# A change to a kernel

A Trainium2 kernel in raw Bass. Each change is traced through the code before it is run; then its result is given, and at the end why.

## The inputs

From the reference program:

~~~python
kernel_name = 'mk_decoder_preln_d1_seqx_r8_e365d6'
~~~

The reference program's inputs, by name, type and shape:

~~~text
x: float32 [8, 128, 512]
ctx_4096: float32 [8, 128, 512]
L0_attn_Wq: float32 [512, 512]
L0_attn_Wk: float32 [128, 512]
L0_attn_Wv: float32 [128, 512]
L0_attn_Wo: float32 [512, 512]
L0_xattn_Wq: float32 [512, 4096]
L0_xattn_Wk: float32 [512, 512]
L0_xattn_Wv: float32 [512, 512]
L0_xattn_Wo: float32 [4096, 512]
L0_ffn_gate_w: float32 [512, 8]
L0_ffn_up_w: float32 [512, 1024]
L0_ffn_down_w: float32 [1024, 512]
L0_ffn_fc1_w: float32 [512, 256]
L0_ffn_fc2_w: float32 [256, 512]
L0_ffn_expert_w: float32 [256, 256]
L0_ffn_ln_gamma: float32 [512]
L0_ffn_ln_beta: float32 [512]
~~~

## The kernel

This version passes the check below. Parts that the changes do not touch are left out, as marked.

~~~python
from contextlib import ExitStack
import numpy as np
import concourse.bass as bass
from concourse import mybir
F32 = mybir.dt.float32
F32R = mybir.dt.float32r
ALU = mybir.AluOpType
ACT = mybir.ActivationFunctionType
AX = mybir.AxisListType
P = 128
NB = 8
D = 512
KC = D // P
EPS = 1e-5
SH, SKV, SD = 32, 8, 16
SG = SH // SKV
S_SCALE = 1.0 / float(np.sqrt(SD))
MASKED = -float(2.0 ** 126)
XH, XKV, XD = 32, 4, 128
XG = XH // XKV
KEYS = 2 * P
X_SCALE = 1.0 / float(np.sqrt(XD))
DUOS = NB * XG // 2
PB = XG // 2
INT, LAT, NE = 1024, 256, 8
IC, LC = INT // P, LAT // P
KB = 1024
def decoder_layer(nc, x, ctx, s_wq, s_wk, s_wv, s_wo, x_wq, x_wk, x_wv, x_wo, gate_w, up_w, down_w,
                  fc1_w, fc2_w, expert_w, gamma, beta, rope, out):
    with ExitStack() as stack:
        def sem(name):
            return stack.enter_context(nc.semaphore(name))
        at, cursor = {}, 16512
        for region, size in (("X", 16 * KB), ("XT", 32 * KB), ("WQ", 32 * KB), ("WO", 32 * KB),
                             ("Q", 32 * KB), ("O", 16 * KB), ("KV", 12 * KB), ("P", 8 * KB),
                             ("PT", 8 * KB), ("ST", 8 * KB), ("F", 9 * KB + 512), ("C", 2 * KB)):
            at[region] = cursor
            cursor += size
        def sb(name, region, kb, shape, dt=F32):
            return nc.alloc_sbuf_tensor_at(name, [P, *shape], dt, offset=at[region] + int(kb * KB))
        def f32(ap):
            return ap.bitcast(F32)
# ... lines 43 to 52 left out
        top8 = sb("top8", "C", 1.5625, [2, NE])
        route = sb("route", "C", 1.6875, [2])
        mv1 = sb("mv1", "C", 1.71875, [2])
        rstd1 = sb("rstd1", "C", 1.8125, [1])
        var1 = sb("var1", "C", 1.84375, [1])
        stats1 = sb("stats1", "C", 1.875, [6])
        XTh = sb("XTh", "XT", 0, [KC, NB * P], F32R)
        XTl = sb("XTl", "XT", 16, [KC, NB * P], F32R)
        SQh = sb("SQh", "WO", 0, [KC, D], F32R)
        SQl = sb("SQl", "WO", 8, [KC, D], F32R)
        SOh = sb("SOh", "WO", 16, [SG, D], F32R)
        SOl = sb("SOl", "WO", 24, [SG, D], F32R)
        XKh = sb("XKh", "Q", 0, [KC, D], F32R)
        XKl = sb("XKl", "Q", 8, [KC, D], F32R)
        XVh = sb("XVh", "Q", 16, [KC, D], F32R)
        XVl = sb("XVl", "Q", 24, [KC, D], F32R)
        SKVh = sb("SKVh", "KV", 0, [KC, 2 * P], F32R)
        SKVl = sb("SKVl", "KV", 4, [KC, 2 * P], F32R)
        xnTh = sb("xnTh", "KV", 8, [KC, P], F32R)
        xnTl = sb("xnTl", "KV", 10, [KC, P], F32R)
        KVst = sb("KVst", "O", 0, [XKV, 1024], F32R)
        Kbdh = sb("Kbdh", "WQ", 0, [KC, D], F32R)
        QTh = sb("QTh", "WQ", 8, [KC, P], F32R)
        KTh = sb("KTh", "WQ", 10, [KC, P], F32R)
        HTh = sb("HTh", "WQ", 12, [KC, KEYS], F32R)
        Kbdl = sb("Kbdl", "WQ", 16, [KC, D], F32R)
        QTl = sb("QTl", "WQ", 24, [KC, P], F32R)
        KTl = sb("KTl", "WQ", 26, [KC, P], F32R)
        HTl = sb("HTl", "WQ", 28, [KC, KEYS], F32R)
        Pa = sb("Pa", "P", 0, [3, D])
        cx = sb("cx", "P", 6, [D])
        PTah = sb("PTah", "PT", 0, [2, D], F32R)
        PTal = sb("PTal", "PT", 4, [2, D], F32R)
        xn = sb("xn", "ST", 0, [D])
        xn2 = sb("xn2", "ST", 2, [D])
        kr = sb("kr", "ST", 4, [D])
        mask_r = sb("mask_r", "ST", 6.5, [P], F32R)
        a_max = sb("a_max", "ST", 7, [SH])
        a_nb = sb("a_nb", "ST", 7.125, [SH])
        a_sum = sb("a_sum", "ST", 7.25, [SH])
        a_rec = sb("a_rec", "ST", 7.375, [SH])
        mask_f = sb("mask_f", "ST", 7.5, [P])
        VBW = P + SD
        Vbdh = sb("Vbdh", "F", 0, [SKV * VBW], F32R)
        Vbdl = sb("Vbdl", "F", 4.5, [SKV * VBW], F32R)
        OTh, OTl = PTah[:, 0, :], PTal[:, 0, :]
        temp_h = sb("temp_h", "XT", 0, [KC, NB * P])
        temp_l = sb("temp_l", "XT", 16, [KC, NB * P])
        last2, last1 = slice((NB - 2) * P, (NB - 1) * P), slice((NB - 1) * P, NB * P)
        rope_q1, rope_q2, q_rot = temp_h[:, :, last1], temp_l[:, :, last1], temp_l[:, :, last2]
        rope_k1, rope_k2 = temp_h[:, 0, last2], temp_h[:, 1, last2]
        q_first = sb("q_first", "PT", 0, [KC, P])
        rawQ = sb("rawQ", "O", 0, [KC, D])
        rawO = sb("rawO", "O", 8, [KC, D])
        rawOg = sb("rawOg", "XT", 0, [KC, D])
        rawKV = sb("rawKV", "P", 0, [2, D])
        rawXK = sb("rawXK", "XT", 8, [KC, D])
        rawXV = sb("rawXV", "XT", 16, [KC, D])
        WQh = sb("WQh", "WQ", 0, [XG, KC, P], F32R)
        WQl = sb("WQl", "WQ", 16, [XG, KC, P], F32R)
        WOh = sb("WOh", "WO", 0, [XG, D], F32R)
        WOl = sb("WOl", "WO", 16, [XG, D], F32R)
        Qh = sb("Qh", "Q", 0, [2, XG, KEYS], F32R)
        Ql = sb("Ql", "Q", 16, [2, XG, KEYS], F32R)
        Oh = sb("Oh", "O", 0, [2, XG, P], F32R)
        Ol = sb("Ol", "O", 8, [2, XG, P], F32R)
        KV = sb("KV", "KV", 0, [3, 1024], F32R)
        Pb = sb("Pb", "P", 0, [4, 2, KEYS])
        PTh = sb("PTh", "PT", 0, [2, D], F32R)
        PTl = sb("PTl", "PT", 4, [2, D], F32R)
        raw = sb("raw", "ST", 0, [4, D])
        raw_first = sb("raw_first", "WO", 0, [XG, D])
        b_max = sb("b_max", "F", 8, [4, 2])
        b_nb = sb("b_nb", "F", 8.0625, [4, 2])
        b_sum = sb("b_sum", "F", 8.125, [4, 2])
        b_rec = sb("b_rec", "F", 8.1875, [4, 2])
        UPh = sb("UPh", "WQ", 0, [KC, INT], F32R)
        UPl = sb("UPl", "WQ", 16, [KC, INT], F32R)
        DNh = sb("DNh", "XT", 0, [IC, D], F32R)
        DNl = sb("DNl", "XT", 16, [IC, D], F32R)
        F1h = sb("F1h", "Q", 0, [KC, LAT], F32R)
        F2h = sb("F2h", "Q", 4, [LC, D], F32R)
        HBh = sb("HBh", "Q", 8, [IC, KEYS], F32R)
        F1l = sb("F1l", "Q", 16, [KC, LAT], F32R)
        F2l = sb("F2l", "Q", 20, [LC, D], F32R)
        HBl = sb("HBl", "Q", 24, [IC, KEYS], F32R)
        EXh = sb("EXh", "KV", 8, [LC, LAT], F32R)
        EXl = sb("EXl", "KV", 10, [LC, LAT], F32R)
        xn3 = sb("xn3", "F", 0, [2, D])
        GTh = sb("GTh", "F", 4, [KC, P], F32R)
        GTl = sb("GTl", "F", 6, [KC, P], F32R)
        gate_raw = sb("gate_raw", "F", 8.5, [KC, NE])
        X3h = sb("X3h", "KV", 0, [KC, KEYS], F32R)
        X3l = sb("X3l", "KV", 4, [KC, KEYS], F32R)
        gam = sb("gam", "WO", 0, [D])
        bet = sb("bet", "WO", 2, [D])
        ysh = sb("ysh", "WO", 12, [2, D])
        yy = sb("yy", "WO", 16, [2, D])
        yo = sb("yo", "WO", 20, [2, D])
        xb = sb("xb", "WO", 24, [2, D])
        lgT = sb("lgT", "WO", 28, [KEYS])
        logits = sb("logits", "WO", 29.25, [2, NE])
        hr = sb("hr", "O", 0, [2, D])
        hq = sb("hq", "O", 4, [2, D])
        LTh = sb("LTh", "O", 8, [LC, KEYS], F32R)
        LTl = sb("LTl", "O", 10, [LC, KEYS], F32R)
        ETh = sb("ETh", "O", 12, [LC, KEYS], F32R)
        ETl = sb("ETl", "O", 14, [LC, KEYS], F32R)
        kv_scratch = nc.dram_tensor("kv_scratch", (XKV, NB, P, 1024), F32, kind="Internal").ap()
        bank = [stack.enter_context(nc.psum_tensor(f"bank{i}", [P, 512], F32)) for i in range(8)]
        def split3(pe, dst, lh, ll, rh, rl, start, stop):
            pe.matmul(dst, lh, rh, start=start, stop=False)
            pe.matmul(dst, lh, rl, start=False, stop=False)
            return pe.matmul(dst, ll, rh, start=False, stop=stop)
        ld_x0, ld_x, ld_q, ld_kv, ld_o, ld_xk, ld_xv, ld_rope, ld_cx, st_kv, st_xt = (sem(n) for n in (
            "ld_x0", "ld_x", "ld_q", "ld_kv", "ld_o", "ld_xk", "ld_xv", "ld_rope", "ld_cx", "st_kv", "st_xt"))
        g_const, g_rstd1, g_rstd, g_kbd, g_norm, g_xw = (sem(n) for n in (
            "g_const", "g_rstd1", "g_rstd", "g_kbd", "g_norm", "g_xw"))
        pe_w, pe_xn, pe_ht, pe_qkv, pe_kvp, pe_qk, pe_s, pe_pt, pe_pv, pe_wo = (sem(n) for n in (
            "pe_w", "pe_xn", "pe_ht", "pe_qkv", "pe_kvp", "pe_qk", "pe_s", "pe_pt", "pe_pv", "pe_wo"))
        a_w, a_xn, a_ht, a_v, a_kvp, a_qk, a_exp, a_pt, a_o = (sem(n) for n in (
            "a_w", "a_xn", "a_ht", "a_v", "a_kvp", "a_qk", "a_exp", "a_pt", "a_o"))
        a_wog, a_xw, v_xw = sem("a_wog"), sem("a_xw"), sem("v_xw")
        v_c, v_w, v_st, v_xn, v_xnl, v_htl, v_rt, v_qr, v_vl, v_kvl, v_qkl, v_kbd, v_mx, v_nb, \
            v_rec, v_ptl, v_ol, v_x2, v_st2, v_xn2 = (sem(n) for n in (
                "v_c", "v_w", "v_st", "v_xn", "v_xnl", "v_htl", "v_rt", "v_qr", "v_vl", "v_kvl",
                "v_qkl", "v_kbd", "v_mx", "v_nb", "v_rec", "v_ptl", "v_ol", "v_x2", "v_st2", "v_xn2"))
        b_ld_first = sem("b_ld_first")
        b_ld = [sem(f"b_ld{i}") for i in range(4)]
        b_kv = [sem(f"b_kv{i}") for i in range(3)]
        b_pe_q, b_pe_s, b_pe_pt, b_pe_pv, b_pe_wo = (sem(n) for n in (
            "b_pe_q", "b_pe_s", "b_pe_pt", "b_pe_pv", "b_pe_wo"))
        b_a_w, b_a_q, b_a_exp, b_a_pt, b_a_o = (sem(n) for n in (
            "b_a_w", "b_a_q", "b_a_exp", "b_a_pt", "b_a_o"))
        b_v_mx, b_v_nb, b_v_rec, b_v_pt, b_v_q, b_v_o, b_v_x = (sem(n) for n in (
            "b_v_mx", "b_v_nb", "b_v_rec", "b_v_pt", "b_v_q", "b_v_o", "b_v_x"))
        b_g_w, b_g_norm = sem("b_g_w"), sem("b_g_norm")
        ld_gate, c_ld, c_out = sem("ld_gate"), sem("c_ld"), [sem("c_out0"), sem("c_out1")]
        c_pe_x, c_pe_g, c_pe_gt, c_pe_h, c_pe_l, c_pe_e, c_pe_y = (sem(n) for n in (
            "c_pe_x", "c_pe_g", "c_pe_gt", "c_pe_h", "c_pe_l", "c_pe_e", "c_pe_y"))
        c_a_x, c_a_g, c_a_hr, c_a_h, c_a_l, c_a_y = (sem(n) for n in (
            "c_a_x", "c_a_g", "c_a_hr", "c_a_h", "c_a_l", "c_a_y"))
        c_v_g0, c_v_st, c_v_xn, c_v_x, c_v_h2, c_v_h, c_v_l, c_v_r, c_v_y, c_v_n = (
            sem(n) for n in ("c_v_g0", "c_v_st", "c_v_xn", "c_v_x", "c_v_h2", "c_v_h", "c_v_l",
                             "c_v_r", "c_v_y", "c_v_n"))
        c_g_r, c_g_xb = sem("c_g_r"), sem("c_g_xb")
        W0 = XG
        WPG = 2 * XG
        ffn_chunks = (
            [(up_w[kc * P:(kc + 1) * P, n * D:(n + 1) * D], UPh[:, kc, n * D:(n + 1) * D],
              UPl[:, kc, n * D:(n + 1) * D]) for kc in range(KC) for n in range(INT // D)]
            + [(fc1_w[c * 2 * P:(c + 1) * 2 * P, :].rearrange("(k p) n -> p k n", p=P),
                F1h[:, 2 * c:2 * c + 2, :], F1l[:, 2 * c:2 * c + 2, :]) for c in range(KC // 2)]
            + [(fc2_w[c * P:(c + 1) * P, :], F2h[:, c, :], F2l[:, c, :]) for c in range(LC)]
            + [(down_w[c * P:(c + 1) * P, :], DNh[:, c, :], DNl[:, c, :]) for c in range(IC)]
            + [(expert_w.rearrange("(k p) n -> p k n", p=P), EXh[:, :, :], EXl[:, :, :])])
        NUP = KC * INT // D
        NFC = KC // 2 + LC
        NF = len(ffn_chunks)
        def wq_src(g, h):
            return x_wq.rearrange("(k p) (h n) -> h p k n", p=P, n=XD)[XG * g + h]
        def wo_src(g, h):
            return x_wo.rearrange("(h p) n -> h p n", p=XD)[XG * g + h]
        def chunk_steps(last):
            steps = [((0, 0, 1, 2, 3, 4, 5, 5)[h], "wo", h) for h in range(XG)]
            if not last:
                steps += [(17 + h, "wq", h) for h in range(XG)]
            else:
                steps += [(17 + i, "ffn", i) for i in range(NUP)]
                steps += [(24 + (i - NUP) // 2, "ffn", i) for i in range(NUP, NUP + NFC)]
                steps += [(26 + (i - NUP - NFC) * 2 // 3, "ffn", i) for i in range(NUP + NFC, NF)]
            return steps
        def raw_view(slot, dst):
            v = raw[:, slot, :]
            if len(dst.shape) == 3:
                v = v.rearrange("p (k n) -> p k n", k=dst.shape[1])
            return v
        def targets(kind, i):
            if kind == "wo":
                return WOh[:, i, :], WOl[:, i, :]
            if kind == "wq":
                return WQh[:, i, :, :], WQl[:, i, :, :]
            return ffn_chunks[i][1:]
        WBANK = (2, 3, 4, 5, 6, 7, 4, 5, 6, 7)
        QBANK = (2, 3, 5, 4)
        LN3_STEPS = (22, 24)
        VBANK = (4, 1)
        block = stack.enter_context(nc.Block())
        @block.sync
        def _(sp):
            sp.dma_start(x_res[:, 0, :], x[0]).then_inc(ld_x0, 16)
            sp.dma_start(rope_t[:], rope).then_inc(ld_rope, 16)
            sp.dma_start(rawQ[:], s_wq.rearrange("(m p) n -> p m n", p=P)).then_inc(ld_q, 16)
            sp.dma_start(rawKV[:, 0, :], s_wk).then_inc(ld_kv, 16)
            sp.dma_start(rawKV[:, 1, :], s_wv).then_inc(ld_kv, 16)
            sp.dma_start(rawO[:], s_wo.rearrange("(m p) n -> p m n", p=P)).then_inc(ld_o, 16)
            sp.dma_start(rawXK[:], x_wk.rearrange("(k p) n -> p k n", p=P)).then_inc(ld_xk, 16)
            sp.dma_start(rawXV[:], x_wv.rearrange("(k p) n -> p k n", p=P)).then_inc(ld_xv, 16)
            sp.dma_start(x_res[:, 1:, :], x[1:].rearrange("b t d -> t b d")).then_inc(ld_x, 16)
            sp.dma_start(cx[:], ctx[0]).then_inc(ld_cx, 16)
            sp.sem_inc(st_xt, 32)
            sp.sem_inc(st_kv, 16)
            def keep(b):
                sp.wait_ge(v_htl, 2 * b + 2)
                for src, dst in ((HTh, XTh), (HTl, XTl)):
                    sp.dma_start(f32(dst[:].rearrange("p k (b n) -> p b k n", b=NB)[:, b]),
                                 f32(src[:, :, P:KEYS])).then_inc(st_xt, 16)
            def store_kv(b):
                sp.wait_ge(v_kvl, 4 * b + 8)
                sp.dma_start(kv_scratch[:, b].rearrange("g p n -> p g n"), f32(KVst[:])).then_inc(st_kv, 16)
            with sp.Fori(0, NB - 1) as b:
                next_ctx = sp.snap(b + 1)
                sp.wait_ge(pe_ht, 2 * b + 1)
                sp.dma_start(cx[:], ctx[next_ctx]).then_inc(ld_cx, 16)
                keep(b)
                store_kv(b)
            sp.wait_ge(pe_qkv, 2 * NB)
            for h in range(XG):
                sp.dma_start(raw_first[:, h, :].rearrange("p (k n) -> p k n", k=KC), wq_src(0, h)).then_inc(b_ld_first, 16)
            sp.wait_ge(st_kv, 16 * NB)
            for b in range(3):
                sp.dma_start(f32(KV[:, b, :]), kv_scratch[0, b]).then_inc(b_kv[b], 16)
            keep(NB - 1)
            sp.wait_ge(pe_pv, NB)
            sp.dma_start(gate_raw[:], gate_w.rearrange("(k p) n -> p k n", p=P)).then_inc(ld_gate, 16)
            store_kv(NB - 1)
            sp.wait_ge(st_kv, 16 * NB + 16)
            sp.wait_ge(pe_ht, 2 * NB)
            def first_loads(g):
                for n in range(4):
                    src = wo_src(g, n)
                    sp.wait_ge(b_g_w, W0 + WPG * g + n - 3)
                    sp.dma_start(raw[:, n, :], src).then_inc(b_ld[n], 16)
# ... lines 286 to 323 left out
        def _(gp):
# ... lines 325 to 333 left out
            def inv_std1(b):
                gp.wait_ge(v_st, b + 1)
                gp.tensor_tensor(rstd1[:], var1[:], half[:], ALU.pow).then_inc(g_rstd1, 1)
# ... lines 337 to 345 left out
            def diagonal_keys(b, ms):
                for m in ms:
                    gp.wait_ge(a_qk, 2 * b + 2)
                    src = f32(KTh[:, m, :]).unsqueeze(1).to_broadcast([P, SG, P])
                    gp.tensor_tensor(Kbdh[:, m, :].rearrange("p (c k) -> p c k", c=SG), src,
                                     bd_mask[:].unsqueeze(2).to_broadcast([P, SG, P]), ALU.mult).then_inc(g_kbd, 1)
            def lo_part(src, count, dst, hi):
                gp.wait_ge(b_a_w, count)
                gp.tensor_tensor(dst, src, f32(hi), ALU.subtract).then_inc(b_g_w, 1)
            def first_wq_lo(h):
                lo_part(raw_first[:, h, :].rearrange("p (k n) -> p k n", k=KC), h + 1, WQl[:, h, :, :], WQh[:, h, :, :])
            def batch(b, last):
                for j in range(SKV):
# ... lines 359 to 362 left out
                    gp.tensor_tensor(pj, pj, a_rec[:, SG * j:SG * j + SG].unsqueeze(2).to_broadcast([P, SG, P]),
                                     ALU.mult).then_inc(g_norm, 1)
                if not last:
                    diagonal_keys(b + 1, (0, 1))
# ... lines 367 to 380 left out
            def norm(g, k):
                gp.wait_ge(b_v_rec, DUOS * g + k + 1)
                pk = Pb[:, k % 4, :, :]
                gp.tensor_tensor(pk, pk, b_rec[:, k % 4, :].unsqueeze(2).to_broadcast([P, 2, KEYS]),
                                 ALU.mult).then_inc(b_g_norm, 1)
            def inv_std(n):
                gp.wait_ge(c_v_st, n)
                gp.tensor_tensor(rstd[:], var_eps[:], half[:], ALU.pow).then_inc(c_g_r, 1)
# ... lines 389 to 408 left out
            def pair(c, last):
                for t in range(2):
                    gp.wait_ge(c_ld, 32)
                    gp.wait_ge(c_v_n, 6 * c + 6)
                    gp.tensor_tensor(xb[:, t, :], x_res[:, 2 * c + t, :], bet[:], ALU.add).then_inc(c_g_xb, 1)
                for t in range(2 if last else 4):
                    inv_std(4 * c + t + 3)
# ... lines 416 to 419 left out
        def _(pe):
# ... lines 421 to 431 left out
            def turn_xn(b):
                pe.wait_ge(v_xn, b + 1)
                for kc in range(KC):
                    op = pe.transpose(bank[0][:, kc * P:(kc + 1) * P], xn[:, kc * P:(kc + 1) * P], ident[:])
                op.then_inc(pe_xn, 1)
            def q_product(kcs):
                for kc in kcs:
                    op = split3(pe, bank[1][:], xnTh[:, kc, :], xnTl[:, kc, :], SQh[:, kc, :], SQl[:, kc, :],
                                kc == 0, kc == KC - 1)
                if KC - 1 in kcs:
                    op.then_inc(pe_qkv, 1)
            def kv_product(kcs):
                for kc in kcs:
                    op = split3(pe, bank[0][:, 0:2 * P], xnTh[:, kc, :], xnTl[:, kc, :], SKVh[:, kc, :],
                                SKVl[:, kc, :], kc == 0, kc == KC - 1)
                if KC - 1 in kcs:
                    op.then_inc(pe_qkv, 1)
            def turn_qk(b, q):
                pe.wait_ge(v_qr, 2 * b + 2)
                for m in range(KC):
                    op = pe.transpose(bank[2][:, m * P:(m + 1) * P], q[:, m, :], ident[:])
                op.then_inc(pe_qk, 1)
                for m in range(KC):
                    op = pe.transpose(bank[3][:, m * P:(m + 1) * P], kr[:, m * P:(m + 1) * P], ident[:])
                op.then_inc(pe_qk, 1)
            def turn_context(b):
                pe.wait_ge(ld_cx, 16 * b + 16)
                for kc in range(KC):
                    op = pe.transpose(bank[1][:, kc * P:(kc + 1) * P], cx[:, kc * P:(kc + 1) * P], ident[:])
                op.then_inc(pe_ht, 1)
            def cross_values(t, kcs):
                for kc in kcs:
                    op = split3(pe, bank[VBANK[t]][:], HTh[:, kc, t * P:(t + 1) * P], HTl[:, kc, t * P:(t + 1) * P],
                                XVh[:, kc, :], XVl[:, kc, :], kc == 0, kc == KC - 1)
                if KC - 1 in kcs:
                    op.then_inc(pe_kvp, 1)
            def cross_keys(n):
                for gg in range(2):
                    g = 2 * n + gg
                    dst = bank[6 + n][:, gg * KEYS:(gg + 1) * KEYS]
                    for kc in range(KC):
                        op = split3(pe, dst, XKh[:, kc, g * XD:(g + 1) * XD], XKl[:, kc, g * XD:(g + 1) * XD],
                                    HTh[:, kc, :], HTl[:, kc, :], kc == 0, kc == KC - 1)
                op.then_inc(pe_kvp, 1)
# ... lines 476 to 489 left out
            def queries(g_count, head, pair, bk):
                pe.wait_ge(b_g_w, g_count)
                for kc in range(KC):
                    op = split3(pe, bank[bk][:, (head % 2) * KEYS:(head % 2 + 1) * KEYS],
                                WQh[:, head, kc, :], WQl[:, head, kc, :],
                                XTh[:, kc, pair * KEYS:(pair + 1) * KEYS], XTl[:, kc, pair * KEYS:(pair + 1) * KEYS],
                                kc == 0, kc == KC - 1)
                op.then_inc(b_pe_q, 1)
# ... lines 498 to 508 left out
                def values(j):
                    pe.wait_ge(v_ptl, SKV * b + j + 1)
                    if j == 0:
                        pe.wait_ge(v_vl, b + 1)
                        pe.wait_ge(a_v, b + 1)
                    op = split3(pe, bank[7][:], Vbdh[:, j * P:(j + 1) * P], Vbdl[:, j * P:(j + 1) * P],
                                PTah[:, j % 2, :], PTal[:, j % 2, :], j == 0, j == SKV - 1)
                    if j == SKV - 1:
                        op.then_inc(pe_pv, 1)
# ... lines 518 to 614 left out
            def out_piece(g, b, i):
                pe.wait_ge(b_v_o, DUOS * g + PB * b + i + 2)
                pe.wait_ge(b_g_w, W0 + WPG * g + 2 * i + 2)
                if i == 0:
                    pe.wait_ge(b_v_x, NB * g + b + 1)
                for h in range(2):
                    head = 2 * i + h
                    op = split3(pe, bank[7][:], Oh[:, b % 2, head, :], Ol[:, b % 2, head, :], WOh[:, head, :],
                                WOl[:, head, :], head == 0, head == XG - 1)
                op.then_inc(b_pe_wo, 1)
            def turn_x3(c):
                for t in range(2):
                    pe.wait_ge(c_v_xn, 2 * c + t + 1)
                    for kc in range(KC):
                        op = pe.transpose(bank[2 + t][:, kc * P:(kc + 1) * P], xn3[:, t, kc * P:(kc + 1) * P],
                                          ident[:])
                    op.then_inc(c_pe_x, 1)
# ... lines 632 to 686 left out
            def pair(c, last):
                pe.wait_ge(c_v_x, 2 * c + 2)
                pe.wait_ge(c_v_y, 2 * c + 1)
                for kc in range(KC):
                    op = split3(pe, bank[0][:, 0:KEYS], GTh[:, kc, :], GTl[:, kc, :], X3h[:, kc, :], X3l[:, kc, :],
                                kc == 0, kc == KC - 1)
                op.then_inc(c_pe_g, 1)
                pe.wait_ge(c_v_y, 2 * c + 2)
                for m in range(LC):
                    for kc in range(KC):
                        op = split3(pe, bank[1][:, m * KEYS:(m + 1) * KEYS], F1h[:, kc, m * P:(m + 1) * P],
                                    F1l[:, kc, m * P:(m + 1) * P], X3h[:, kc, :], X3l[:, kc, :], kc == 0, kc == KC - 1)
                op.then_inc(c_pe_l, 1)
                for n in range(IC // 2):
                    for mm in range(2):
                        m = 2 * n + mm
                        for kc in range(KC):
                            op = split3(pe, bank[2 + n][:, mm * KEYS:(mm + 1) * KEYS], UPh[:, kc, m * P:(m + 1) * P],
                                        UPl[:, kc, m * P:(m + 1) * P], X3h[:, kc, :], X3l[:, kc, :],
                                        kc == 0, kc == KC - 1)
                    op.then_inc(c_pe_h, 1)
                    if n == 0:
                        pe.wait_ge(c_a_g, c + 2)
                        for t in range(2):
                            op = pe.transpose(bank[0][:, KEYS + t * P:KEYS + (t + 1) * P],
                                              lgT[:, t * P:(t + 1) * P], ident[:])
                        op.then_inc(c_pe_gt, 1)
                    if n == 1:
                        pe.wait_ge(b_g_w, W0 + WPG * (XKV - 1) + XG + NF)
                        pe.wait_ge(c_v_l, 2 * c + 1)
                        for m in range(LC):
                            for kc in range(LC):
                                op = split3(pe, bank[1][:, m * KEYS:(m + 1) * KEYS], EXh[:, kc, m * P:(m + 1) * P],
                                            EXl[:, kc, m * P:(m + 1) * P], LTh[:, kc, :], LTl[:, kc, :],
                                            kc == 0, kc == LC - 1)
                        op.then_inc(c_pe_e, 1)
                pe.wait_ge(c_v_l, 2 * c + 2)
                pe.wait_ge(c_v_r, c + 1)
                for t in range(2):
                    for kc in range(LC):
                        op = split3(pe, bank[t][:], ETh[:, kc, t * P:(t + 1) * P], ETl[:, kc, t * P:(t + 1) * P],
                                    F2h[:, kc, :], F2l[:, kc, :], kc == 0, kc == LC - 1)
                    op.then_inc(c_pe_y, 1)
                if not last:
                    pe.wait_ge(c_v_h, 4 * c + 2)
                    turn_x3(c + 1)
                pe.wait_ge(b_v_x, NB * XKV + 1)
                for t in range(2):
                    for m in range(IC):
                        if t == 0 and m % 2 == 0:
                            pe.wait_ge(c_v_h, 4 * c + m // 2 + 1)
                        op = split3(pe, bank[6 + t][:], HBh[:, m, t * P:(t + 1) * P], HBl[:, m, t * P:(t + 1) * P],
                                    DNh[:, m, :], DNl[:, m, :], m == 0, m == IC - 1)
                    op.then_inc(c_pe_y, 1)
            with pe.Fori(0, NB // 2 - 1) as c:
                pair(c, False)
            pair(NB // 2 - 1, True)
        @block.scalar
        def _(act):
            def hi(dst, src):
                return act.activation(dst, src, ACT.Copy)
            def weight_a(n):
                act.wait_ge(pe_w, n + 1)
                if n < 4:
                    dst = SQh[:, n, :]
                elif n < 6:
                    dst = SKVh[:, 2 * (n - 4):2 * (n - 4) + 2, :].rearrange("p k n -> p (k n)")
                else:
                    dst = SOh[:, n - 6, :]
                hi(dst, bank[WBANK[n]][:]).then_inc(a_w, 1)
            def xn_hi(b):
                act.wait_ge(pe_xn, b + 1)
                hi(xnTh[:], bank[0][:].rearrange("p (k n) -> p k n", k=KC)).then_inc(a_xn, 1)
            def values_hi(b):
                act.wait_ge(pe_qkv, 2 * b + 2)
                hi(Vbdh[:].rearrange("p (j c) -> p j c", c=VBW)[:, :, 0:SD],
                   bank[0][:, P:2 * P].rearrange("p (j d) -> p j d", j=SKV)).then_inc(a_v, 1)
            def qk_hi(b):
                act.wait_ge(pe_qk, 2 * b + 1)
                hi(QTh[:], bank[2][:].rearrange("p (k n) -> p k n", k=KC)).then_inc(a_qk, 1)
                act.wait_ge(pe_qk, 2 * b + 2)
                hi(KTh[:], bank[3][:].rearrange("p (k n) -> p k n", k=KC)).then_inc(a_qk, 1)
            def context_hi(b):
                act.wait_ge(pe_ht, 2 * b + 1)
                hi(HTh[:, :, 0:P], bank[1][:].rearrange("p (k n) -> p k n", k=KC)).then_inc(a_ht, 1)
            def latents_hi(b):
                act.wait_ge(pe_ht, 2 * b + 2)
                act.wait_ge(st_xt, 32 * b + 32)
                hi(HTh[:, :, P:KEYS], bank[0][:].rearrange("p (k n) -> p k n", k=KC)).then_inc(a_ht, 1)
            def cross_values_hi(b, t):
                act.wait_ge(pe_kvp, 4 * b + 3 * t + 1)
                hi(KVst[:, :, 2 * KEYS + t * P:2 * KEYS + (t + 1) * P],
                   bank[VBANK[t]][:].rearrange("p (g n) -> p g n", g=XKV)).then_inc(a_kvp, 1)
            def cross_keys_hi(b, n):
                act.wait_ge(pe_kvp, 4 * b + n + 2)
                hi(KVst[:, 2 * n:2 * n + 2, 0:KEYS],
                   bank[6 + n][:].rearrange("p (g n) -> p g n", g=2)).then_inc(a_kvp, 1)
            def probs(b, j):
                act.wait_ge(v_nb, SKV * b + j + 1)
                if j >= 3:
                    act.wait_ge(pe_pt, SKV * b + j - 2)
                for c in range(SG):
                    h = SG * j + c
                    op = act.activation(Pa[:, j % 3, c * P:(c + 1) * P], bank[2 + j % 3][:, c * P:(c + 1) * P],
                                        ACT.Exp, bias=a_nb[:, h:h + 1], scale=S_SCALE, accum_out=a_sum[:, h:h + 1])
                op.then_inc(a_exp, 1)
            def first_wq(h):
                act.wait_ge(b_ld_first, 16 * XG)
                hi(WQh[:, h, :, :], raw_first[:, h, :].rearrange("p (k n) -> p k n", k=KC)).then_inc(b_a_w, 1)
# ... lines 796 to 839 left out
            act.wait_ge(v_c, 2)
            values_hi(0)
            act.wait_ge(ld_xv, 16)
            hi(XVh[:], rawXV[:]).then_inc(a_xw, 1)
            for j in range(3):
                probs(0, j)
            with act.Fori(0, NB - 1) as b:
                batch(b, False)
            batch(NB - 1, True)
            def weight(slot, loads, hi_dst):
                act.wait_ge(b_ld[slot], 16 * loads)
                hi(hi_dst, raw_view(slot, hi_dst)).then_inc(b_a_w, 1)
            def probs_b(g, k):
                act.wait_ge(b_v_nb, DUOS * g + k + 1)
                for h in range(2):
                    op = act.activation(Pb[:, k % 4, h, :], bank[k % 3][:, h * KEYS:(h + 1) * KEYS], ACT.Exp,
                                        bias=b_nb[:, k % 4, h:h + 1], scale=X_SCALE,
                                        accum_out=b_sum[:, k % 4, h:h + 1])
                op.then_inc(b_a_exp, 1)
            def queries(count, fill, parity, bk=6):
                act.wait_ge(b_pe_q, 2 * count)
                hi(Qh[:, parity, 2 * fill:2 * fill + 2, :],
                   bank[bk][:].rearrange("p (h n) -> p h n", h=2)).then_inc(b_a_q, 1)
            act.wait_ge(pe_kvp, 4 * NB)
            act.wait_ge(st_xt, 32 * NB + 32)
            for h in range(6, XG):
                first_wq(h)
            for f in range(4):
                queries(f + 1, f, 0, QBANK[f])
            probs_b(0, 0)
            probs_b(0, 1)
            act.wait_ge(b_g_w, W0)
            act.wait_ge(ld_gate, 16)
            act.wait_ge(c_v_g0, 2)
            hi(GTh[:, :, 0:NE], gate_raw[:]).then_inc(c_a_g, 1)
            def outputs(g, k):
                act.wait_ge(b_pe_pv, DUOS * g + k + 1)
                b, i = k // PB, k % PB
                hi(Oh[:, b % 2, 2 * i:2 * i + 2, :],
                   bank[5][:, 0:KEYS].rearrange("p (h n) -> p h n", h=2)).then_inc(b_a_o, 1)
            def group(g, last):
                chunks = chunk_steps(last)
                for k in range(DUOS):
                    act.wait_ge(b_pe_pt, DUOS * g + k + 1)
                    hi(PTh[:, k % 2, :], bank[3 + k % 2][:]).then_inc(b_a_pt, 1)
                    if k + 2 < DUOS:
                        probs_b(g, k + 2)
                    elif not last:
                        probs_b(g + 1, k + 2 - DUOS)
                    for n, (step, kind, i) in enumerate(chunks):
                        if step == k:
                            if kind == "wo":
                                act.wait_ge(b_pe_wo, PB * NB * g + 1)
                            elif kind == "wq" or i < NUP:
                                act.wait_ge(b_pe_q, XG + DUOS * g + 17 + i)
                            elif i < NUP + NFC:
                                act.wait_ge(b_pe_s, DUOS * g + 24)
                            elif i < NF - 1:
                                act.wait_ge(b_pe_q, XG + DUOS * g + 24)
                            else:
                                act.wait_ge(b_pe_pv, DUOS * g + 24)
                            weight(n % 4, 4 * g + n // 4 + 1, targets(kind, i)[0])
                    if k % 2 == 1 and (k < DUOS - XG or not last):
                        queries(4 + 16 * g + k // 2 + 1, (k % XG) // 2, (k // XG + 1) % 2)
                    if k:
                        outputs(g, k - 1)
                outputs(g, DUOS - 1)
            with act.Fori(0, XKV - 1) as g:
                group(g, False)
            group(XKV - 1, True)
            def x3_hi(c):
                for t in range(2):
                    act.wait_ge(c_pe_x, 2 * c + t + 1)
                    hi(X3h[:, :, t * P:(t + 1) * P],
                       bank[2 + t][:].rearrange("p (k n) -> p k n", k=KC)).then_inc(c_a_x, 1)
            def pair(c, last):
                act.wait_ge(c_pe_g, c + 1)
                hi(lgT[:], bank[0][:, 0:KEYS]).then_inc(c_a_g, 1)
                act.wait_ge(c_pe_l, c + 1)
                hi(LTh[:].rearrange("p m n -> p (m n)"), bank[1][:]).then_inc(c_a_l, 1)
                for n in range(IC // 2):
                    act.wait_ge(c_pe_h, 4 * c + n + 1)
                    act.activation(hr[:, n % 2, :], bank[2 + n][:], ACT.Relu).then_inc(c_a_hr, 1)
                    if n == 2:
                        act.wait_ge(c_pe_e, c + 1)
                        hi(ETh[:].rearrange("p m n -> p (m n)"), bank[1][:]).then_inc(c_a_l, 1)
                    act.wait_ge(c_v_h2, 4 * c + n + 1)
                    hi(HBh[:, 2 * n:2 * n + 2, :].rearrange("p m n -> p (m n)"), hq[:, n % 2, :]).then_inc(c_a_h, 1)
                if not last:
                    x3_hi(c + 1)
                for t in range(2):
                    act.wait_ge(c_pe_y, 4 * c + 3 + t)
                    hi(ysh[:, t, :], bank[6 + t][:]).then_inc(c_a_y, 1)
            x3_hi(0)
            with act.Fori(0, NB // 2 - 1) as c:
                pair(c, False)
            pair(NB // 2 - 1, True)
        @block.vector
        def _(dve):
            def lo(dst, src, hi_part):
                return dve.tensor_tensor(dst, src, f32(hi_part), ALU.subtract)
            dve.memset(f32(Vbdh[:]), 0.0).then_inc(v_c, 1)
            dve.memset(f32(Vbdl[:]), 0.0).then_inc(v_c, 1)
            dve.wait_ge(g_const, 6)
            dve.tensor_copy(ident_r[:], ident[:]).then_inc(v_c, 1)
            dve.tensor_copy(mask_r[:], mask_f[:]).then_inc(v_c, 1)
            def ln1_stats(b):
                dve.drain()
                dve.bn_stats(stats1[:], x_res[:, b, :])
                dve.drain()
                dve.bn_aggr(mv1[:], stats1[:])
                dve.drain()
                dve.tensor_scalar(var1[:], mv1[:, 1:2], EPS, None, ALU.add).then_inc(v_st, 1)
            def weight_a(n):
                dve.wait_ge(a_w, n + 1)
                if n < 4:
                    dst, h = SQl[:, n, :], SQh[:, n, :]
                elif n < 6:
                    dst = SKVl[:, 2 * (n - 4):2 * (n - 4) + 2, :].rearrange("p k n -> p (k n)")
                    h = SKVh[:, 2 * (n - 4):2 * (n - 4) + 2, :].rearrange("p k n -> p (k n)")
                else:
                    dst, h = SOl[:, n - 6, :], SOh[:, n - 6, :]
                lo(dst, bank[WBANK[n]][:], h).then_inc(v_w, 1)
            def norm_stats(src, sem_st):
                dve.drain()
                dve.bn_stats(stats[:], src)
                dve.drain()
                dve.bn_aggr(mv[:], stats[:])
                dve.drain()
                dve.tensor_scalar(var_eps[:], mv[:, 1:2], EPS, None, ALU.add).then_inc(sem_st, 1)
            cosf, sinf = rope_t[:, 0:SD], rope_t[:, SD:2 * SD]
            HD = SD // 2
            def ln1(b):
                dve.wait_ge(g_rstd1, b + 1)
                dve.tensor_scalar(xn[:], x_res[:, b, :], mv1[:, 0:1], rstd1[:], ALU.subtract,
                                  ALU.mult).then_inc(v_xn, 1)
            def ln1_lo(b):
                dve.wait_ge(a_xn, b + 1)
                lo(xnTl[:], bank[0][:].rearrange("p (k n) -> p k n", k=KC), xnTh[:]).then_inc(v_xnl, 1)
            def rotate(src, t1, t2, m, nh):
                s4, a4, b4 = (t.rearrange("p (m h d) -> p m h d", m=m, d=SD) if len(t.shape) == 2 else
                              t.rearrange("p m (h d) -> p m h d", d=SD) for t in (src, t1, t2))
                cos4 = cosf.unsqueeze(1).unsqueeze(1).to_broadcast([P, m, nh, SD])
                sin4 = [sinf[:, n * HD:(n + 1) * HD].unsqueeze(1).unsqueeze(1).to_broadcast([P, m, nh, HD])
                        for n in range(2)]
                dve.tensor_tensor(a4, s4, cos4, ALU.mult).then_inc(v_rt, 1)
                dve.tensor_tensor(b4[:, :, :, 0:HD], s4[:, :, :, HD:SD], sin4[0], ALU.mult).then_inc(v_rt, 1)
                dve.tensor_tensor(b4[:, :, :, HD:SD], s4[:, :, :, 0:HD], sin4[1], ALU.mult).then_inc(v_rt, 1)
            def rope_q(b, t1, t2, q):
                dve.wait_ge(pe_qkv, 2 * b + 1)
                rotate(bank[1][:], t1, t2, KC, SH // KC)
                dve.wait_ge(v_rt, 6 * b + 3)
                dve.tensor_tensor(q, t1, t2, ALU.add).then_inc(v_qr, 1)
            def rope_k(b, t1, t2):
                dve.wait_ge(pe_qkv, 2 * b + 2)
                rotate(bank[0][:, 0:P], t1, t2, 1, SKV)
                dve.wait_ge(v_rt, 6 * b + 6)
                k1, k2 = (t.rearrange("p (j d) -> p j d", d=SD).unsqueeze(2).to_broadcast([P, SKV, SG, SD])
                          for t in (t1, t2))
                dve.tensor_tensor(kr[:].rearrange("p (j g d) -> p j g d", j=SKV, g=SG), k1, k2,
                                  ALU.add).then_inc(v_qr, 1)
            def values_lo(b):
                dve.wait_ge(a_v, b + 1)
                vv = [t[:].rearrange("p (j c) -> p j c", c=VBW)[:, :, 0:SD] for t in (Vbdl, Vbdh)]
                lo(vv[0], bank[0][:, P:2 * P].rearrange("p (j d) -> p j d", j=SKV), vv[1]).then_inc(v_vl, 1)
            def qk_lo(b):
                dve.wait_ge(a_qk, 2 * b + 1)
                lo(QTl[:], bank[2][:].rearrange("p (k n) -> p k n", k=KC), QTh[:]).then_inc(v_qkl, 1)
                dve.wait_ge(a_qk, 2 * b + 2)
                lo(KTl[:], bank[3][:].rearrange("p (k n) -> p k n", k=KC), KTh[:]).then_inc(v_qkl, 1)
            def diagonal_keys(b, ms):
                dve.wait_ge(v_qkl, 2 * b + 2)
                for m in ms:
                    dve.tensor_tensor(Kbdl[:, m, :].rearrange("p (c k) -> p c k", c=SG),
                                      f32(KTl[:, m, :]).unsqueeze(1).to_broadcast([P, SG, P]),
                                      bd_mask[:].unsqueeze(2).to_broadcast([P, SG, P]), ALU.mult).then_inc(v_kbd, 1)
            def latents(b, t):
                dve.wait_ge(a_ht, 2 * b + t + 1)
                src = bank[1 - t][:].rearrange("p (k n) -> p k n", k=KC)
                cols = slice(t * P, (t + 1) * P)
                lo(HTl[:, :, cols], src, HTh[:, :, cols]).then_inc(v_htl, 1)
            def cross_values_lo(b, t):
                dve.wait_ge(a_kvp, 4 * b + 3 * t + 1)
                lo(KVst[:, :, 3 * KEYS + t * P:3 * KEYS + (t + 1) * P],
                   bank[VBANK[t]][:].rearrange("p (g n) -> p g n", g=XKV),
                   KVst[:, :, 2 * KEYS + t * P:2 * KEYS + (t + 1) * P]).then_inc(v_kvl, 1)
            def cross_keys_lo(b, n):
                dve.wait_ge(a_kvp, 4 * b + n + 2)
                lo(KVst[:, 2 * n:2 * n + 2, KEYS:2 * KEYS], bank[6 + n][:].rearrange("p (g n) -> p g n", g=2),
                   KVst[:, 2 * n:2 * n + 2, 0:KEYS]).then_inc(v_kvl, 1)
            def maxima(b, j):
                dve.wait_ge(pe_s, SKV * b + j + 1)
                hs = slice(SG * j, SG * j + SG)
                dve.tensor_reduce(a_max[:, hs], bank[2 + j % 3][:].rearrange("p (c k) -> p c k", c=SG), AX.X,
                                  ALU.max).then_inc(v_mx, 1)
                dve.wait_ge(v_mx, SKV * b + j + 1)
                dve.tensor_scalar(a_nb[:, hs], a_max[:, hs], -S_SCALE, None, ALU.mult).then_inc(v_nb, 1)
            def reciprocals_a(b, j):
                dve.wait_ge(a_exp, SKV * b + j + 1)
                hs = slice(SG * j, SG * j + SG)
                dve.reciprocal(a_rec[:, hs], a_sum[:, hs]).then_inc(v_rec, 1)
            def batch(b, last, stats_ahead):
# ... lines 1042 to 1066 left out
                dve.wait_ge(pe_wo, b + 1)
                dve.tensor_tensor(x_res[:, b, :], x_res[:, b, :], bank[7][:], ALU.add).then_inc(v_x2, 1)
                norm_stats(x_res[:, b, :], v_st2)
                dve.wait_ge(g_rstd, b + 1)
                dve.tensor_scalar(xn2[:], x_res[:, b, :], mv[:, 0:1], rstd[:], ALU.subtract,
                                  ALU.mult).then_inc(v_xn2, 1)
                cross_values_lo(b, 0)
                latents(b, 1)
# ... lines 1075 to 1119 left out
            def maxima_b(g, k):
                dve.wait_ge(b_pe_s, DUOS * g + k + 1)
                dve.tensor_reduce(b_max[:, k % 4, :], bank[k % 3][:].rearrange("p (h k) -> p h k", h=2), AX.X,
                                  ALU.max).then_inc(b_v_mx, 1)
                dve.wait_ge(b_v_mx, DUOS * g + k + 1)
                dve.tensor_scalar(b_nb[:, k % 4, :], b_max[:, k % 4, :], -X_SCALE, None, ALU.mult).then_inc(b_v_nb, 1)
            def reciprocals(g, k):
                dve.wait_ge(b_a_exp, DUOS * g + k + 1)
                dve.reciprocal(b_rec[:, k % 4, :], b_sum[:, k % 4, :]).then_inc(b_v_rec, 1)
            def queries(count, fill, parity, bk=6):
                dve.wait_ge(b_a_q, count)
                lo(Ql[:, parity, 2 * fill:2 * fill + 2, :], bank[bk][:].rearrange("p (h n) -> p h n", h=2),
                   Qh[:, parity, 2 * fill:2 * fill + 2, :]).then_inc(b_v_q, 1)
            def residual(g, b):
                dve.wait_ge(b_pe_wo, PB * NB * g + PB * b + PB + 1)
                dve.tensor_tensor(x_res[:, b, :], x_res[:, b, :], bank[7][:], ALU.add).then_inc(b_v_x, 1)
            dve.memset(f32(GTh[:]), 0.0).then_inc(c_v_g0, 1)
            dve.memset(f32(GTl[:]), 0.0).then_inc(c_v_g0, 1)
            dve.wait_ge(c_v_g0, 2)
            dve.sem_inc(b_v_pt, 2)
            dve.sem_inc(b_v_o, 1)
            dve.sem_inc(b_v_x, 1)
            def ln3(c, t, n):
                dve.wait_ge(c_g_r, n)
                dve.tensor_scalar(xn3[:, t, :], x_res[:, 2 * c + t, :], mv[:, 0:1], rstd[:], ALU.subtract,
                                  ALU.mult).then_inc(c_v_xn, 1)
            def x3_lo(c):
                for t in range(2):
                    dve.wait_ge(c_a_x, 2 * c + t + 1)
                    lo(X3l[:, :, t * P:(t + 1) * P], bank[2 + t][:].rearrange("p (k n) -> p k n", k=KC),
                       X3h[:, :, t * P:(t + 1) * P]).then_inc(c_v_x, 1)
            for f in range(4):
                queries(f + 1, f, 0, QBANK[f])
            for k in range(2):
                maxima_b(0, k)
            for k in range(2):
                reciprocals(0, k)
            dve.wait_ge(c_a_g, 1)
            lo(GTl[:, :, 0:NE], gate_raw[:], GTh[:, :, 0:NE]).then_inc(c_v_g0, 1)
            def outputs(g, k):
                dve.wait_ge(b_a_o, DUOS * g + k + 1)
                b, i = k // PB, k % PB
                lo(Ol[:, b % 2, 2 * i:2 * i + 2, :], bank[5][:, 0:KEYS].rearrange("p (h n) -> p h n", h=2),
                   Oh[:, b % 2, 2 * i:2 * i + 2, :]).then_inc(b_v_o, 1)
            def group(g, last):
                for k in range(DUOS):
                    gg, kk = (g, k + 2) if k + 2 < DUOS else (g + 1, k + 2 - DUOS)
                    ahead = k + 2 < DUOS or not last
                    if ahead:
                        maxima_b(gg, kk)
                    dve.wait_ge(b_a_pt, DUOS * g + k + 1)
                    lo(PTl[:, k % 2, :], bank[3 + k % 2][:], PTh[:, k % 2, :]).then_inc(b_v_pt, 1)
                    if ahead:
                        reciprocals(gg, kk)
                    if k >= PB and k % PB == PB - 1:
                        residual(g, k // PB - 1)
                    if k % 2 == 1 and (k < DUOS - XG or not last):
                        queries(4 + 16 * g + k // 2 + 1, (k % XG) // 2, (k // XG + 1) % 2)
                    if k:
                        outputs(g, k - 1)
                    if last:
                        if k - 2 in LN3_STEPS:
                            ln3(0, LN3_STEPS.index(k - 2), LN3_STEPS.index(k - 2) + 1)
                        if k in LN3_STEPS:
                            norm_stats(x_res[:, LN3_STEPS.index(k), :], c_v_st)
                outputs(g, DUOS - 1)
                if last:
                    x3_lo(0)
                residual(g, NB - 1)
            with dve.Fori(0, XKV - 1) as g:
                group(g, False)
            group(XKV - 1, True)
            def pair(c, last):
                dve.wait_ge(c_a_l, 2 * c + 1)
                lo(LTl[:].rearrange("p m n -> p (m n)"), bank[1][:],
                   LTh[:].rearrange("p m n -> p (m n)")).then_inc(c_v_l, 1)
                for n in range(IC // 2):
                    dve.wait_ge(c_a_hr, 4 * c + n + 1)
                    dve.scalar_tensor_tensor(out=hq[:, n % 2, :], in0=bank[2 + n][:], scalar=0.0, in1=hr[:, n % 2, :],
                                             op0=ALU.max, op1=ALU.mult).then_inc(c_v_h2, 1)
                    if n == 2:
                        dve.wait_ge(c_a_l, 2 * c + 2)
                        lo(ETl[:].rearrange("p m n -> p (m n)"), bank[1][:],
                           ETh[:].rearrange("p m n -> p (m n)")).then_inc(c_v_l, 1)
                    dve.wait_ge(c_a_h, 4 * c + n + 1)
                    lo(HBl[:, 2 * n:2 * n + 2, :].rearrange("p m n -> p (m n)"), hq[:, n % 2, :],
                       HBh[:, 2 * n:2 * n + 2, :].rearrange("p m n -> p (m n)")).then_inc(c_v_h, 1)
                    if n == 1:
                        dve.wait_ge(c_pe_gt, c + 1)
                        dve.tensor_copy(logits[:], bank[0][:, KEYS:2 * KEYS].rearrange(
                            "p (t n) -> p t n", t=2)[:, :, 0:NE])
                        dve.drain()
                        for t in range(2):
                            dve.max(top8[:, t, :], logits[:, t, :])
                        dve.drain()
                        dve.tensor_tensor(route[:], top8[:, :, 0], top8[:, :, 1], ALU.add).then_inc(c_v_r, 1)
                    if not last and n in (0, 2):
                        norm_stats(x_res[:, 2 * c + 2 + n // 2, :], c_v_st)
                        ln3(c + 1, n // 2, 4 * c + 3 + n // 2)
                if not last:
                    x3_lo(c + 1)
                for t in range(2):
                    dve.wait_ge(c_a_y, 2 * c + t + 1)
                    dve.wait_ge(c_v_r, c + 1)
                    dve.scalar_tensor_tensor(out=yy[:, t, :], in0=bank[t][:], scalar=route[:, t:t + 1],
                                             in1=ysh[:, t, :], op0=ALU.mult, op1=ALU.add).then_inc(c_v_y, 1)
                    norm_stats(yy[:, t, :], c_v_st)
                    dve.wait_ge(c_g_r, 4 * c + t + (3 if last else 5))
                    dve.scalar_tensor_tensor(out=yy[:, t, :], in0=yy[:, t, :], scalar=mv[:, 0:1], in1=gam[:],
                                             op0=ALU.subtract, op1=ALU.mult).then_inc(c_v_n, 1)
                    dve.wait_ge(c_v_n, 6 * c + 3 * t + 7)
                    dve.wait_ge(c_g_xb, 2 * c + t + 1)
                    dve.wait_ge(c_out[t], 16 * c + 16)
                    dve.scalar_tensor_tensor(out=yo[:, t, :], in0=yy[:, t, :], scalar=rstd[:], in1=xb[:, t, :],
                                             op0=ALU.mult, op1=ALU.add).then_inc(c_v_n, 2)
            dve.sem_inc(c_v_y, 2)
            dve.sem_inc(c_v_n, 6)
            with dve.Fori(0, NB // 2 - 1) as c:
                pair(c, False)
            pair(NB // 2 - 1, True)
def rope_tables():
    f = np.float32
    inv = (f(1.0) / np.power(f(500000.0), np.arange(0, SD, 2, dtype=np.float32) / f(SD))).astype(f)
    wavelen = (f(2.0 * np.pi) / inv).astype(f)
    lo, hi, factor, ctx = f(1.0), f(4.0), f(32.0), f(1024)
    freq = np.where(wavelen > ctx / lo, inv / factor, inv).astype(f)
    smooth = ((ctx / wavelen - lo) / (hi - lo)).astype(f)
    smoothed = ((f(1.0) - smooth) * freq / factor + smooth * freq).astype(f)
    medium = ~(wavelen < ctx / lo) & ~(wavelen > ctx / hi)
    freq = np.where(medium, smoothed, freq).astype(f)
    ang = (np.arange(P, dtype=np.float32)[:, None] * freq[None, :]).astype(f)
    cos, sin = np.cos(ang), np.sin(ang)
    return np.concatenate([cos, cos, -sin, sin], axis=1).astype(f)
_INS = ["x", "ctx_4096", "L0_attn_Wq", "L0_attn_Wk", "L0_attn_Wv", "L0_attn_Wo", "L0_xattn_Wq", "L0_xattn_Wk",
        "L0_xattn_Wv", "L0_xattn_Wo", "L0_ffn_gate_w", "L0_ffn_up_w", "L0_ffn_down_w", "L0_ffn_fc1_w",
        "L0_ffn_fc2_w", "L0_ffn_expert_w", "L0_ffn_ln_gamma", "L0_ffn_ln_beta"]
def kernel(**inputs):
    import numpy as _np
    import concourse.bacc as _bacc
    from concourse import mybir as _mybir
    from concourse.bass_utils import run_bass_kernel_spmd as _run
    nc = _bacc.Bacc("TRN2", target_bir_lowering=False, num_devices=1)
    arrays, args = {}, []
    for name in _INS:
        a = _np.ascontiguousarray(inputs[name])
        arrays[f"in_{name}_dram"] = a
        args.append(nc.dram_tensor(f"in_{name}_dram", a.shape, _mybir.dt.from_np(a.dtype), kind="ExternalInput").ap())
    table = rope_tables()
    arrays["rope_dram"] = table
    args.append(nc.dram_tensor("rope_dram", table.shape, _mybir.dt.from_np(table.dtype), kind="ExternalInput").ap())
    args.append(nc.dram_tensor("out_0_dram", (NB, P, D), F32, kind="ExternalOutput").ap())
    decoder_layer(nc, *args)
    r = _run(nc, [arrays], core_ids=[0])
    return r.results[0]["out_0_dram"]
~~~

## The check

Each version is built for the chip and then run in the instruction-level simulator with its race detector on. The run must end, and the outputs must be finite and agree with the reference within bounds. A version can fail by a data race, a semaphore race, a deadlock, NaN or inf, wrong values, a read of memory that it has not written, or a refusal by the build. The simulator fills memory that was never written with NaN and refuses most reads of bytes that still belong to an earlier tile. The race detector takes semaphore waits and drains, with what follows from them, as order. Queue order serves between TensorE's matmuls and transposes, except in the row-tile case below; on another engine it does not order a compute instruction's write after an earlier compute instruction's read, whatever the distance. It also counts as data races, when nothing orders them, two engines on one PSUM bank and 32-partition quadrant, reads included; two matmuls from different row tiles of one tiling mode into one bank and quadrant; and two Pool instructions in which different Q7 cores both read or both write the same 16 partitions, the cores being counted from each operand's start partition. A wait on an engine's compute instruction covers its earlier compute instructions. Most reads of SBUF or PSUM bytes last written under another tensor's name are refused, padding included.

## Change 1, to the kernel above

~~~diff
--- before.py
+++ after.py
@@ -146,7 +146,7 @@
         X3l = sb("X3l", "KV", 4, [KC, KEYS], F32R)
         gam = sb("gam", "WO", 0, [D])
         bet = sb("bet", "WO", 2, [D])
-        ysh = sb("ysh", "WO", 12, [2, D])
+        yr = sb("yr", "WO", 12, [2, D])
         yy = sb("yy", "WO", 16, [2, D])
         yo = sb("yo", "WO", 20, [2, D])
         xb = sb("xb", "WO", 24, [2, D])
@@ -190,8 +190,8 @@
         ld_gate, c_ld, c_out = sem("ld_gate"), sem("c_ld"), [sem("c_out0"), sem("c_out1")]
         c_pe_x, c_pe_g, c_pe_gt, c_pe_h, c_pe_l, c_pe_e, c_pe_y = (sem(n) for n in (
             "c_pe_x", "c_pe_g", "c_pe_gt", "c_pe_h", "c_pe_l", "c_pe_e", "c_pe_y"))
-        c_a_x, c_a_g, c_a_hr, c_a_h, c_a_l, c_a_y = (sem(n) for n in (
-            "c_a_x", "c_a_g", "c_a_hr", "c_a_h", "c_a_l", "c_a_y"))
+        c_a_x, c_a_g, c_a_hr, c_a_h, c_a_l = (sem(n) for n in (
+            "c_a_x", "c_a_g", "c_a_hr", "c_a_h", "c_a_l"))
         c_v_g0, c_v_st, c_v_xn, c_v_x, c_v_h2, c_v_h, c_v_l, c_v_r, c_v_y, c_v_n = (
             sem(n) for n in ("c_v_g0", "c_v_st", "c_v_xn", "c_v_x", "c_v_h2", "c_v_h", "c_v_l",
                              "c_v_r", "c_v_y", "c_v_n"))
@@ -927,9 +927,6 @@
                     hi(HBh[:, 2 * n:2 * n + 2, :].rearrange("p m n -> p (m n)"), hq[:, n % 2, :]).then_inc(c_a_h, 1)
                 if not last:
                     x3_hi(c + 1)
-                for t in range(2):
-                    act.wait_ge(c_pe_y, 4 * c + 3 + t)
-                    hi(ysh[:, t, :], bank[6 + t][:]).then_inc(c_a_y, 1)
             x3_hi(0)
             with act.Fori(0, NB // 2 - 1) as c:
                 pair(c, False)
@@ -1216,13 +1213,15 @@
                     if not last and n in (0, 2):
                         norm_stats(x_res[:, 2 * c + 2 + n // 2, :], c_v_st)
                         ln3(c + 1, n // 2, 4 * c + 3 + n // 2)
+                for t in range(2):
+                    dve.wait_ge(c_pe_y, 4 * c + 1 + t)
+                    dve.tensor_scalar(yr[:, t, :], bank[t][:], route[:, t:t + 1], None, ALU.mult).then_inc(c_v_y, 1)
                 if not last:
                     x3_lo(c + 1)
                 for t in range(2):
-                    dve.wait_ge(c_a_y, 2 * c + t + 1)
-                    dve.wait_ge(c_v_r, c + 1)
-                    dve.scalar_tensor_tensor(out=yy[:, t, :], in0=bank[t][:], scalar=route[:, t:t + 1],
-                                             in1=ysh[:, t, :], op0=ALU.mult, op1=ALU.add).then_inc(c_v_y, 1)
+                    dve.wait_ge(c_pe_y, 4 * c + 3 + t)
+                    dve.wait_ge(c_v_y, 2 * c + 3 + t)
+                    dve.tensor_tensor(yy[:, t, :], yr[:, t, :], bank[6 + t][:], ALU.add)
                     norm_stats(yy[:, t, :], c_v_st)
                     dve.wait_ge(c_g_r, 4 * c + t + (3 if last else 5))
                     dve.scalar_tensor_tensor(out=yy[:, t, :], in0=yy[:, t, :], scalar=mv[:, 0:1], in1=gam[:],
~~~

### Trace

1. The diff in order.
   - `ysh` becomes `yr`, with the same bytes (region WO, 12 to 16 KB, [P, 2, 512] fp32).
   - Semaphore `c_a_y` is dropped.
   - ScalarE's `pair` loses two waits on `c_pe_y` (4c+3, 4c+4) and two copies of `bank[6 + t]`.
   - VectorE's `pair` gains two `tensor_scalar` ops before `x3_lo(c + 1)`. Each waits on `c_pe_y` 4c+1+t, reads `bank[t]` and `route`, writes `yr` and increments `c_v_y`.
   - The final loop loses its waits on `c_a_y` and `c_v_r`. It gains waits on `c_pe_y` 4c+3+t and `c_v_y` 2c+3+t, then a `tensor_tensor` of `yr` and `bank[6 + t]` into `yy` with no increment.

2. Counts of `c_pe_y`. TensorE increments it four times per pair: twice after the F2h products into banks 0 and 1, twice after the DNh products into banks 6 and 7.
   - c=0: 1, 2, 3, 4. c=1: 5, 6, 7, 8. c=3: 13, 14, 15, 16.
   - The new waits are 4c+1 and 4c+2 for banks 0 and 1, and 4c+3 and 4c+4 for banks 6 and 7. Each names its own producer, and all increments come from TensorE in order.

3. Counts of `c_v_y`. `dve.sem_inc(c_v_y, 2)` precedes the loop, and each pair adds 2 from the `tensor_scalar` ops.
   - c=0: 3, 4. c=1: 5, 6. c=3: 9, 10.
   - The wait `2 * c + 3 + t` asks for 3, 4 at c=0 and 9, 10 at c=3, exactly the write of `yr[:, t, :]`. The same-engine read after write is therefore ordered by a semaphore.

4. Can `route` be read stale now that `c_v_r` is no longer waited on by VectorE? `route` is written by `dve.tensor_tensor(route[:], ...).then_inc(c_v_r, 1)`. The new reader waits on `c_pe_y` 4c+1, incremented by a matmul that TensorE issues only after `pe.wait_ge(c_v_r, c + 1)`. That chain carries the order. The next pair's write of `route` comes after many drains, so it is also ordered after these reads.

5. Banks 0 and 1 may be released earlier now. Does that let TensorE overwrite something unread?
   - In pair c+1 TensorE waits `c_v_y` 2c+3 before bank 0 and 2c+4 before bank 1, which are the increments of the ops that read those banks. The later loop no longer reads either bank.
   - ScalarE's next reads of them wait on `c_pe_g` and `c_pe_l`, given after those TensorE waits. Its read of bank 1 into `ETh` in pair c precedes `c_v_l` 2c+2, which TensorE awaits before the F2h products. No two engines meet in one bank.

6. Banks 6 and 7 used to be protected by ScalarE's copy, then `c_a_y`, then `c_v_y`. `c_v_y` now comes before the read of `bank[6 + t]`. Can TensorE start the DNh products of pair c+1 while VectorE still reads pair c's result?
   - Before those matmuls TensorE passes `pe.wait_ge(c_v_l, 2 * c + 1)`, which is 3 for the second pair. Value 3 is given by the `LTl` subtraction of VectorE's second pair, behind both `yy` additions of the first.
   - TensorE also passes `c_v_h` 5 before m=0. A wait on an engine's compute instruction covers its earlier compute instructions, so both reads are finished. The same holds for c=2 (`c_v_l` 5) and c=3 (`c_v_l` 7).
   - At c=0 the earlier users of banks 6 and 7 are handled by `pe.wait_ge(b_v_x, NB * XKV + 1)`, unchanged. While VectorE reads bank 6, TensorE may write bank 7: different banks.

7. ScalarE loses its waits on `c_pe_y` and may run ahead into pair c+1. Its writes there, those of `X3h` in `x3_hi` apart:
   - `lgT` waits on `c_pe_g` c+2, which follows the earlier transposes and the DNh products of pair c on TensorE.
   - `LTh` waits on `c_pe_l`, `ETh` on `c_pe_e`, and `HBh` on `c_pe_h` 4(c+1)+n+1, each later in TensorE's order than the last reader.
   - `hr[:, 0, :]` was last read by VectorE at n=2 of pair c, already covered by `c_v_h2` 4c+3; slot 1 by 4c+4.
   - VectorE's own `HBl` write goes through `c_a_h`, hence through `c_pe_h`. None of these needed the removed waits.

8. Is the moved first write of `yr` too early for WO 12 to 16 KB? Those bytes are `WOh` heads 6 and 7, read by `out_piece`. VectorE runs `residual(XKV - 1, NB - 1)` before any `pair`, waiting `b_pe_wo` 4·8·3 + 28 + 4 + 1 = 129, the last output piece if the count begins at 1, as the wait's offset indicates; the line that starts it is left out. Independently, the `c_pe_y` 1 matmul sits behind TensorE's group work. `gam`, `bet`, `yy` and the others occupy different bytes. `yr` is fully written under its own name before it is read.

9. `yy` is written without an increment. The next call, `norm_stats(yy[:, t, :], c_v_st)`, opens with `dve.drain()`, so `bn_stats` reads finished data. The previous pair's read of `yy` into `yo` lies before many drains, and so does the previous read of `yr`. Write-after-read is covered for both. The neighbours `stats`, `mv`, `var_eps` and `rstd` are untouched by the new ops, and the `c_v_st` counts stay 4c+3 to 4c+6.

10. Could the earlier wait before `x3_lo` form a cycle? `c_pe_y` 4c+1 and 4c+2 need `c_v_l` 2c+2 and `c_v_r` c+1, both given by VectorE inside the n loop above. After them TensorE goes to `turn_x3(c + 1)`, needing `c_v_h` 4c+2 and `c_v_xn` 2c+4, also already given. ScalarE's `x3_hi` then feeds `x3_lo`. The DNh products need only `c_v_h` and `b_v_x`. The Pool's reciprocal square roots follow `c_v_st`, and its `xb` writes wait on `c_v_n` of the previous pair. The graph runs forward, and the last pair has fewer waits.

11. Operands. `tensor_scalar` takes one PSUM fp32 input and a [P, 1] SBUF scalar. `tensor_tensor` takes one SBUF and one PSUM input. The Trainium skill's PSUM page allows at most one PSUM tensor input per VectorE instruction, and this is kept. Shapes are [P, 512] throughout. The value, bank·route + shared part, is the same formula.

12. Lines of the SP and Pool blocks are left out, and whether one names `c_a_y` is not visible. The printed Pool `pair` does not use it.

13. Weighing: no printed line leads to a failure. The riskiest new access is VectorE's direct read of `bank[6 + t]` after `c_v_y` has already been given. It is closed by `pe.wait_ge(c_v_l, 2 * c + 1)` of the next pair, with `c_v_h` behind it. The forecast is a pass.

Verdict before the run: it passes the check (chance of passing: 93 in 100).

### Result

The version passed the check.

## Why change 1 passed

A near version failed with a data race:

~~~text
RaceCondition: Single-core race (core 0)
READ(yr_150) without proper synchronization with prior op WRITE(yr_150) which is DVE instruction #1299, but this READ is only synchronized with DVE instructions through #1298.
Prior Instruction I-7985 : DVE TensorScalarPtr wait:S[c_pe_y]>=R[DVE_tmp_7901] out=[dt.float32@yr_150_set:[[1024, 128], [1, 512]]] in=[dt.float32@bank0_set:[[512, 128], [1, 512]], dt.float32@route_60_set:[[2, 128], [1, 1]]] op0=AluOpType.mult reverse0=False op1=AluOpType.bypass reverse1=False apply_transpose=False is_tensor_scalar_addr=False is_scalar_tensor_tensor=False is_tensor_tensor_scan=False negate_second_output=False  update:S[c_v_y]++1
[cut]
~~~

From that version to this one:

~~~diff
--- before.py
+++ after.py
@@ -1221,4 +1221,5 @@
                 for t in range(2):
                     dve.wait_ge(c_pe_y, 4 * c + 3 + t)
+                    dve.wait_ge(c_v_y, 2 * c + 3 + t)
                     dve.tensor_tensor(yy[:, t, :], yr[:, t, :], bank[6 + t][:], ALU.add)
                     norm_stats(yy[:, t, :], c_v_st)
~~~

The easiest place to break was the hand-over of `yr` between two VectorE instructions. `tensor_scalar` writes `yr[:, t, :]` and increments `c_v_y`; the later `tensor_tensor` reads it. The line `dve.wait_ge(c_v_y, 2 * c + 3 + t)` orders them: the counter starts at 2, so c=0 gives and awaits 3 and 4, and c=3 gives and awaits 9 and 10.

The near version lacks only that line. Its message names the write (`in` is `bank0`, so t=0; instruction #1299, `update:S[c_v_y]++1`) and a read of `yr` synchronized only through #1298. The remaining wait, `c_pe_y` 4c+3+t, comes from DNh products that TensorE issues before it next waits on `c_v_y`, so it carries nothing about `yr`.

The deciding rule is in the check, which takes waits and drains as order, and the Trainium skill's VectorE page agrees: queue order and the pipeline's own flush do not make a same-engine read after write safe.

The other risks close too. `route` is ordered through `pe.wait_ge(c_v_r, c + 1)` ahead of `c_pe_y` 4c+1. The next pair's first writes of banks 0 and 1 wait on `c_v_y` given by the ops that read them. The next pair's write of banks 6 and 7 waits on `c_v_l` and `c_v_h` given by later VectorE instructions.

On a chip. No chip run of this version is shown, and a pass in the simulator leaves that open.

The trace in hindsight. The forecast was right. Step 3 decided it: it counted `c_v_y` as 3, 4 up to 9, 10 and tied it to the `yr` write, which the near run confirms as the needed wait. Step 13 ranked the `bank[6 + t]` read as riskier; that access was sound, and no run shows it failing.

One false count: step 9 says "the `c_v_st` counts stay 4c+3 to 4c+6". That holds for c=0 to 2; the last pair gives only 15 and 16, that is 4c+3 and 4c+4. The outcome does not depend on it.

Step 8 leaned partly on the left-out start of `b_pe_wo`, and step 12 on left-out SP and Pool lines; the pass settles both for the simulator.

To carry over. When a VectorE instruction is split in two through an SBUF buffer, check that a wait or drain covers the first half's completion before the second half reads, since a wait on the other operand's producer need not cover it.
